# A change to a kernel

A Trainium2 kernel in raw Bass. Each change is traced through the code before it is run; then its result is given, and at the end why.

## The inputs

From the reference program:

~~~python
kernel_name = 'mk_vit_tower_d4_tok_img1024_r4_b042b9'
~~~

The reference program's inputs, by name, type and shape:

~~~text
x: float32 [16, 3, 112, 112]
L0_tok_W1: float32 [768, 256]
L0_tok_b1: float32 [256]
L0_tok_W2: float32 [256, 256]
L0_tok_b2: float32 [256]
L0_attn_Wq: float32 [512, 256]
L0_attn_Wkv_down: float32 [64, 256]
L0_attn_Wk_up: float32 [512, 64]
L0_attn_Wv_up: float32 [512, 64]
L0_attn_Wo: float32 [256, 512]
L0_ffn_Wg: float32 [256, 8]
L0_ffn_Ws1: float32 [256, 512]
L0_ffn_Ws3: float32 [256, 512]
L0_ffn_Ws2: float32 [512, 256]
L0_ffn_We1: float32 [8, 256, 512]
L0_ffn_We3: float32 [8, 256, 512]
L0_ffn_We2: float32 [8, 512, 256]
L1_attn_W1_q: float32 [64, 256]
L1_attn_W2_q: float32 [64, 256]
L1_attn_W1_k: float32 [64, 256]
L1_attn_W2_k: float32 [64, 256]
L1_attn_W_v: float32 [256, 256]
L1_attn_b_v: float32 [256]
L1_attn_W_out: float32 [256, 256]
L1_attn_b_out: float32 [256]
L1_ffn_w1: float32 [1024, 256]
L1_ffn_b1: float32 [1024]
L1_ffn_w2: float32 [256, 1024]
L1_ffn_b2: float32 [256]
L2_attn_Wq: float32 [256, 256]
L2_attn_bq: float32 [256]
L2_attn_Wk: float32 [256, 256]
L2_attn_bk: float32 [256]
L2_attn_Wv: float32 [256, 256]
L2_attn_bv: float32 [256]
L2_attn_Wo: float32 [256, 256]
L2_attn_bo: float32 [256]
L2_attn_conv_w: float32 [16, 16, 3]
L2_attn_conv_b: float32 [16]
L2_ffn_q_proj_w: float32 [128, 256]
L2_ffn_router_w: float32 [48, 128]
L2_ffn_aux_keys: float32 [1024, 128]
L2_ffn_aux_values: float32 [1024, 256]
L2_ffn_reliability_mask: float32 [1024]
L2_ffn_unc_w1: float32 [64, 256]
L2_ffn_unc_b1: float32 [64]
L2_ffn_unc_w2: float32 [1, 64]
L2_ffn_unc_b2: float32 [1]
L2_ffn_gate_w1: float32 []
L2_ffn_gate_bias: float32 []
L3_attn_Wq: float32 [256, 256]
L3_attn_Wk: float32 [256, 256]
L3_attn_Wv: float32 [256, 256]
L3_attn_Wo: float32 [256, 256]
L3_ffn_W_r: float32 [256, 256]
L3_ffn_W_k: float32 [256, 256]
L3_ffn_W_v: float32 [256, 256]
L3_ffn_mu_r: float32 [256]
L3_ffn_mu_k: float32 [256]
~~~

## The kernel

This version passes the check below. Parts that the changes do not touch are left out, as marked.

~~~python
from contextlib import ExitStack
from itertools import zip_longest
import numpy as np
import concourse.bass as bass
from concourse import mybir
ALU = mybir.AluOpType
ACT = mybir.ActivationFunctionType
AX = mybir.AxisListType
F32 = mybir.dt.float32
F16 = mybir.dt.float16
F8 = mybir.dt.float8e4
BF = mybir.dt.bfloat16
U32 = mybir.dt.uint32
P = 128
IMAGES = 16
TOK = 49
SLOT = 64
PAIR = 2
TILES = IMAGES // PAIR
LANES = 2
STEPS = TILES // LANES
# ... lines 22 to 26 left out
HEADS = 16
HD = D // HEADS
HPC = P // HD
HPAIRS = HEADS // 2
VW = HD + 1
BIG_HEADS = 8
BIG_HD = 64
BIG_D = BIG_HEADS * BIG_HD
BIG_C = BIG_D // P
# ... lines 36 to 39 left out
EXPERTS = 8
# ... lines 41 to 44 left out
GRAIN = P
SIDES = P // GRAIN
SLOT_TILES = (2 * IMAGES * TOK + EXPERTS * (GRAIN - 1)) // GRAIN * GRAIN // P
# ... lines 48 to 52 left out
LINES = 6
# ... lines 54 to 64 left out
SLOTS = 1024
# ... lines 66 to 69 left out
def done(i, lane):
    return i * LANES + (lane + 1)
# ... lines 72 to 75 left out
def spread(ap, axis, n):
    out = ap.unsqueeze(axis)
    shape = list(out.shape)
    shape[axis] = n
    return out.broadcast_to(shape)
# ... lines 81 to 85 left out
    def done(self, i, lane):
        return i * LANES + (self.base + lane + 1)
class Own:
    def __init__(self, sem):
        self.sem, self.n = sem, 0
class Chain:
    def __init__(self, eng, own):
        self.eng, self.own = eng, own
    def add(self, ins):
        self.own.n += 1
        ins.then_inc(self.own.sem, 1)
        return self.own.n
    def wait(self, n):
        self.eng.wait_ge(self.own.sem, n)
    def link(self, ins):
        self.wait(self.add(ins))
def lanes(i):
    return range(LANES) if i is not None else ()
# ... lines 104 to 111 left out
def build(nc, a, out):
    with ExitStack() as ctx:
        def sb(name, shape, dt=F32):
            return ctx.enter_context(nc.sbuf_tensor(name, shape, dt))
        def sem(name):
            return ctx.enter_context(nc.semaphore(name))
        ps = ctx.enter_context(nc.psum_tensor("ps", [P, 8, 512], F32))
        def bank(lane, k):
            return ps[:, 4 * lane + k, :]
        def banks(lane, k, n):
            return ps[:, 4 * lane + k:4 * lane + k + n, :]
# ... lines 123 to 162 left out
        ident = load("gate", "ident")
# ... lines 164 to 180 left out
        causal = load("gate", "causal")
# ... lines 182 to 196 left out
        for c in range(DC):
            loads["conv"].append((taps[c * SLOT:(c + 1) * SLOT].rearrange("p o s -> p (o s)"),
                                  a["taps"][c * HPC:(c + 1) * HPC].unsqueeze(0).broadcast_to([KWIN, HPC, HEADS * 3])))
# ... lines 200 to 221 left out
        loaded = {g: sem("loaded_" + g) for g in loads}
        def need(eng, group):
            eng.wait_ge(loaded[group], 16 * len(loads[group]))
        h = sb("h", [P, TILES, D])
        stat = sb("stat", [P, LANES, nc.vector.BN_STATS_DIM])
# ... lines 227 to 232 stand in the diff
        credit = sb("credit", [P, 1])
        spare_late = sb("spare_late", [P, LANES])
        spare_act = sb("spare_act", [P, LANES])
        xn = sb("xn", [P, LANES, D])
        xT = sb("xT", [P, LANES, DC, P])
        vbd = sb("vbd", [P, LANES, PAIR, HPAIRS, 2, VW])
        smax = sb("smax", [P, LANES, HEADS])
        rden = sb("rden", [P, LANES, HEADS])
        on = sb("on", [P, LANES, BIG_D])
        oT = sb("oT", [P, LANES, BIG_C, P])
        y = sb("y", [P, LANES, D])
        padded_words = 3300
        padded = sb("padded", [P, padded_words])
        arena_words = 13600
        arena = sb("arena", [P, arena_words])
# ... lines 248 to 256 left out
        shifted = cut.take([P, LANES, DC * PAIR, SLOT + 1])
        zeros = cut.take([P, HALF])
        zeroed = sem("zeroed")
        ones_set = sem("ones_set")
        stored = sem("stored")
# ... lines 262 to 274 left out
        norm_sems = {k: sem("norm_" + k) for k in ("stats", "veps", "rstd", "xn", "xT_psum", "xT")}
        NORMS = ("big", "experts", "lines", "quant", "conv", "memory", "rope", "mix")
        attention_sems = {k: sem("small_" + k) for k in (
# ... lines 278 to 280 left out
        room_sems = {"room": sem("room")}
        ROOMS = ("big", "lines", "quant", "conv", "memory", "rope", "mix")
        early, late_part = Own(sem("dve_early")), Own(sem("dve_late"))
        own_pool = Own(sem("pool_own"))
        def all_read(dve, room, steps=STEPS):
            dve.wait_ge(room["room"], room.base + LANES * steps + LANES)
        def norm_stats(dve, s, chain, i, src=h, into=None):
            into = meanvar if into is None else into
            for l in range(LANES):
                n = chain.add(nc.vector.bn_stats(stat[:, l], src[:, tile_of(i, l)] if src is h else src[:, l]))
            chain.wait(n)
            nc.vector.memset(spare[:], 0.0)
            for l in range(LANES):
                nc.vector.bn_aggr(into[:, l], stat[:, l]).then_inc(s["stats"], 1)
        def norm_power(pool, s, i, lane):
            pool.wait_ge(s["stats"], s.done(i, lane))
            nc.gpsimd.tensor_tensor(rstd[:, lane, 0:1], meanvar[:, lane, 1:2], eps[:, 0:1],
                                    ALU.add).then_inc(s["veps"], 1)
            pool.wait_ge(s["veps"], s.done(i, lane))
            nc.gpsimd.tensor_tensor(rstd[:, lane, 1:2], rstd[:, lane, 0:1], half_power[:, 0:1],
                                    ALU.pow).then_inc(s["rstd"], 1)
        def norm_apply(dve, s, i, lane, into=None):
            dve.wait_ge(s["rstd"], s.done(i, lane))
            nc.vector.tensor_scalar(xn[:, lane] if into is None else into[:, tile_of(i, lane)], h[:, tile_of(i, lane)], meanvar[:, lane, 0:1],
                                    rstd[:, lane, 1:2], ALU.subtract, ALU.mult).then_inc(s["xn"], 1)
        def norm_start(dve, s, chain, nxt, into=None):
# ... lines 307 to 310 left out
            if nxt is not None and nxt + 1 < STEPS:
                norm_stats(dve, s, chain, nxt + 1)
        def norm_finish(dve, s, nxt, into=None):
            if nxt is not None and nxt + 1 < STEPS:
                for l in range(LANES):
                    if into is None:
                        dve.wait_ge(s["xT_psum"], s.done(nxt, l))
                    norm_apply(dve, s, nxt + 1, l, into)
        def norm_powers(pool, s, i):
            for n in ((0, 1) if i == 0 else (i + 1,)):
                if n < STEPS:
                    for l in range(LANES):
                        norm_power(pool, s, n, l)
        def norm_turn(pe, s, i, lane, kept=None):
            pe.wait_ge(s["xn"], s.done(i, lane))
            x = xn[:, lane] if kept is None else kept[:, tile_of(i, lane)]
            for c in range(DC):
                mm = pe.transpose(bank(lane, 0)[:, c * P:(c + 1) * P], x[:, c * P:(c + 1) * P], ident[:])
# ... lines 329 to 346 left out
        def softmax_shift(dve, s, chain, sc, probs, i, lane):
            chain.link(nc.vector.tensor_reduce(smax[:, lane], sc, AX.X, ALU.max))
# ... lines 349 to 359 stand in the diff
            for q in range(HPAIRS):
                mm = pe.transpose(bank(lane, 2 + q // 4)[:, (q % 4) * P:(q % 4 + 1) * P],
                                  flat[:, q * P:(q + 1) * P], ident[:])
            mm.then_inc(s["pT_psum"], 1)
        def probs_keep(act, s, pT, i, lane):
            act.wait_ge(s["pT_psum"], s.done(i, lane))
            nc.scalar.copy(pT[:, lane].rearrange("p (g q) t -> p g (q t)", g=2), banks(lane, 2, 2)
                           ).then_inc(s["pT"], 1)
        def weigh(pe, s, pT, i, lane):
            pe.wait_ge(s["pT"], s.done(i, lane))
            pe.wait_ge(s["v"], s.done(i, lane))
            for q in range(HPAIRS):
                for b in range(PAIR):
                    mm = pe.matmul(bank(lane, 2)[SLOT * b:SLOT * (b + 1), q * 2 * VW:(q + 1) * 2 * VW],
                                   pT[:, lane, q, SLOT * b:SLOT * (b + 1)],
# ... lines 375 to 377 left out
        def normalise(dve, s, chain, bias, i, lane):
# ... lines 379 to 382 left out
            ins = nc.vector.tensor_tensor(dst, o[:, :, 0:HD], spread(rden[:, lane], 2, HD), ALU.mult)
# ... lines 384 to 387 left out
        def heads_turn(pe, s, i, lane):
            pe.wait_ge(s["on"], s.done(i, lane))
            for c in range(DC):
                mm = pe.transpose(bank(lane, 3)[:, c * P:(c + 1) * P], on[:, lane, c * P:(c + 1) * P],
                                  ident[:])
# ... lines 393 to 397 left out
        def project_out(pe, s, w, i, lane, k=2):
# ... lines 399 to 403 left out
        def residual(dve, s, room, chain, bias, i, lane, k=2):
# ... lines 405 to 410 left out
            nc.vector.tensor_tensor(h[:, n], h[:, n], src, ALU.add).then_inc(room["room"], 1)
# ... lines 412 to 414 left out
        common_in, expert_in, x_cleared = sem("common_in"), sem("expert_in"), sem("x_cleared")
# ... lines 416 to 421 left out
        def tokens_stage():
# ... lines 423 to 428 left out
            chunk_in = [sem(f"tok_chunk{g}") for g in range(PC // GROUP)]
            patches_in, hid_clear = sem("patches_in"), sem("tok_hid_clear")
            u_psum, hid_ready, y_psum, y_out = sem("tok_u"), sem("tok_hid"), sem("tok_y"), sem("tok_y_out")
# ... lines 432 to 496 left out
                nc.gpsimd.memset(credit[:], 0.0).then_inc(room_sems["room"], LANES)
            return dict(sync=sync, tensor=tensor, scalar=scalar, vector=vector, gpsimd=gpsimd, hid=(hid, hid_clear))
        def big_stage():
# ... lines 500 to 505 left out
            probs = cut.take([P, LANES, BIG_HEADS, SLOT])
            pT = cut.take([P, LANES, BIG_C, P])
            s = Shared(norm_sems, NORMS.index("big"))
            room = Shared(room_sems, ROOMS.index("big"))
            e = {k: sem("big_" + k) for k in (
# ... lines 511 to 516 left out
            def tensor(pe, before):
# ... lines 518 to 534 left out
                def steps(nxt, cur):
# ... lines 536 to 538 left out
                    for l in lanes(cur):
# ... lines 540 to 549 left out
                        mm.then_inc(e["scores"], 1)
# ... lines 551 to 579 left out
                    for l in lanes(cur):
                        pe.wait_ge(e["probs"], done(cur, l))
# ... lines 582 to 587 left out
                    for l in lanes(cur):
                        pe.wait_ge(e["pT"], done(cur, l))
# ... lines 590 to 605 left out
            def scalar(act, before):
# ... lines 607 to 612 left out
                def steps(nxt, cur):
# ... lines 614 to 623 left out
                    for l in lanes(cur):
                        act.wait_ge(e["shifted"], done(cur, l))
                        nc.scalar.activation(probs[:, l, :, 0:TOK], probs[:, l, :, 0:TOK], ACT.Exp,
                                             scale=float(BIG_HD) ** -0.5).then_inc(e["exps"], 1)
# ... lines 628 to 634 left out
                    for l in lanes(cur):
                        act.wait_ge(e["pT_psum"], done(cur, l))
                        nc.scalar.copy(pT[:, l], bank(l, 2).rearrange("p (q t) -> p q t", q=BIG_C)
                                       ).then_inc(e["pT"], 1)
# ... lines 639 to 644 left out
            def vector(dve, before):
# ... lines 646 to 651 left out
                first, second = Chain(dve, early), Chain(dve, late_part)
                def steps(nxt, cur):
# ... lines 654 to 657 left out
                    for l in lanes(cur):
                        dve.wait_ge(e["scores"], done(cur, l))
                        sc = banks(l, 2, 2)[:, :, 0:BIG_C * TOK].rearrange("p g (m k) -> p g m k", m=BIG_C)
                        mx = smax[:, l, 0:BIG_HEADS].rearrange("p (g m) -> p g m", g=2)
                        second.link(nc.vector.tensor_reduce(mx, sc, AX.X, ALU.max))
                        nc.vector.tensor_tensor(probs[:, l, :, 0:TOK].rearrange("p (m g) k -> p g m k", g=2), sc,
                                                spread(mx, 3, TOK), ALU.subtract).then_inc(e["shifted"], 1)
                    for l in lanes(cur):
# ... lines 666 to 669 left out
                        nc.vector.tensor_tensor(probs[:, l, :, 0:TOK], probs[:, l, :, 0:TOK], spread(rd, 2, TOK), ALU.mult
                                                ).then_inc(e["probs"], 1)
# ... lines 672 to 698 left out
        routed = {}
        def experts_stage():
# ... lines 701 to 709 left out
            both = cut.take([P, TILES + 1, EXPERTS], BF)
            earlier16 = cut.take([P, P], BF)
            ones16 = cut.take([P, P], BF)
# ... lines 713 to 722 left out
            slot_out = sb("slot_out", [P, 2, TILES], U32)[:]
# ... lines 724 to 727 left out
            share = sb("share", [P, 2, TILES])[:]
# ... lines 729 to 739 left out
            s = Shared(norm_sems, NORMS.index("experts"))
            e = {k: sem("moe_" + k) for k in (
                "logit_psum", "gates", "tables", "both", "rank", "slots", "owner",
# ... lines 743 to 749 stand in the diff
                with eng.Fori(0, STEPS - 1) as i:
                    through(front(i + 1, i))
            def in_half(ap, half):
# ... lines 753 to 755 left out
            def sync(sp):
                sp.wait_ge(room_sems["room"], TILES + LANES)
                for x in range(EXPERTS - 2, EXPERTS):
                    load_expert(sp, expert(x), x, expert_in)
                def fetch(i):
# ... lines 761 to 764 left out
                for i in range(AHEAD - 1):
                    fetch(i)
                sp.wait_ge(e["up"], UNITS)
                load_group(sp, "lines")
                for i in range(SLOT_TILES):
                    if i + AHEAD - 1 < SLOT_TILES:
# ... lines 771 to 777 stand in the diff
            def tensor(pe, before):
                need(pe, "gate")
# ... lines 780 to 794 left out
                for i in range(1, STEPS):
# ... lines 796 to 802 left out
                for t in range(TILES):
                    mm = pe.matmul(ps[:, 2, (t + 1) * EXPERTS:n].rearrange("p (t x) -> p t x", x=EXPERTS),
                                   ones16, spread(both[:, t], 1, TILES - t), start=False, stop=(t == TILES - 1))
# ... lines 806 to 915 left out
            def vector(dve, before):
                need(dve, "gate")
                first, second = Chain(dve, early), Chain(dve, late_part)
                def steps(nxt, cur):
# ... lines 920 to 925 left out
                    if cur is not None:
                        second.wait(late_part.n)
# ... lines 928 to 930 left out
                    if nxt is None:
                        second.wait(last)
# ... lines 933 to 956 left out
                chain.link(nc.vector.tensor_tensor(filled, spread(counts, 2, MOST), spread(grains[:, 0:MOST], 1, EXPERTS),
                                                   ALU.is_gt))
                chain.link(nc.vector.tensor_reduce(left, filled, AX.X, ALU.add))
                chain.link(nc.vector.tensor_scalar(sizes, left, float(GRAIN), None, ALU.mult))
                chain.link(nc.vector.tensor_tensor(before_it, spread(sizes, 1, EXPERTS), below[:], ALU.mult))
                chain.link(nc.vector.tensor_reduce(begin, before_it, AX.X, ALU.add))
                chain.link(nc.vector.tensor_tensor(base, ps[:, 2, 0:TILES * EXPERTS].rearrange("p (t x) -> p t x", x=EXPERTS),
                                                   spread(begin, 1, TILES), ALU.add))
                chain.link(nc.vector.tensor_tensor(picked, chosen, spread(base, 1, 2), ALU.mult))
                chain.link(nc.vector.tensor_reduce(slot, picked, AX.X, ALU.add))
# ... lines 967 to 969 left out
                chain.link(nc.vector.tensor_tensor(passed, spread(grains[0:1], 2, EXPERTS), spread(end[0:1], 1, GRAINS),
                                                   ALU.is_ge))
                chain.link(nc.vector.tensor_reduce(owner, passed, AX.X, ALU.add))
                nc.vector.tensor_scalar(owner_index, owner, float(EXPERTS - 1), None, ALU.min).then_inc(e["owner"], 1)
                for unit in range(UNITS):
                    gate_common(unit)
                def add_common(t, tiles):
                    dve.wait_ge(e["y_psum"], tiles + t + 1)
                    nc.vector.scalar_tensor_tensor(out=h[:, t], in0=ps[:, free[t], 0:D], scalar=1.0 / 3.0, in1=h[:, t],
# ... lines 979 to 981 left out
                for i in range(SLOT_TILES + 2):
                    if i < SLOT_TILES:
# ... lines 984 to 986 left out
                    if i >= 2:
                        n = i - 2
                        dve.wait_ge(e["y_psum"], EARLY + n + 1)
                        if n >= LANES:
                            dve.wait_ge(y_out[n % LANES], 16 * (n // LANES))
# ... lines 992 to 997 stand in the diff
                for i in range(STEPS):
                    norm_powers(pool, s, i)
                nc.gpsimd.tensor_copy(earlier16, earlier_rows[:]).then_inc(e["tables"], 1)
                nc.gpsimd.memset(ones16, 1.0).then_inc(e["tables"], 1)
# ... lines 1002 to 1007 stand in the diff
                    for k in range(2):
                        nc.gpsimd.indirect_dma_start(x_slots[:], bass.IndirectOffsetOnAxis(ap=slot_in[:, k, t:t + 1], axis=0),
                                                     kept[:, t], None).then_inc(e["sent"], 16)
                for k in range(LANES):
                    pool.wait_ge(y_out[k], 16 * SLOT_TILES // LANES)
# ... lines 1013 to 1028 left out
            routed["fetch"], routed["add"] = fetch_back, add_back
            return dict(sync=sync, tensor=tensor, scalar=scalar, vector=vector, gpsimd=gpsimd)
        second_words = LANES * (HEADS * (KPAD + SLOT) + HPAIRS * P)
        def small_buffers():
            cut = Carver(arena, arena_words)
            v = {
                "scores": cut.take([P, LANES, HEADS, KPAD]),
                "probs": cut.take([P, LANES, HEADS, SLOT]),
                "pT": cut.take([P, LANES, HPAIRS, P]),
                "kbd": cut.take([P, LANES, DC * PAIR * HPC * KPAD]),
                "qkT": cut.take([P, LANES, 2 * DC, P]),
            }
            v["qT"] = v["qkT"][:, :, 0:DC]
            v["kT"] = v["qkT"][:, :, DC:]
# ... lines 1043 to 1049 stand in the diff
            squares = cut.take([P, LANES, 2 * HEADS, LINES])
            norms = cut.take([P, LANES, 2 * HEADS])
            s = Shared(norm_sems, NORMS.index("lines"))
            t = Shared(attention_sems, ATTENTIONS.index("lines"))
            room = Shared(room_sems, ROOMS.index("lines"))
            e = {k: sem("line_" + k) for k in ("qk", "norm", "minors", "clamped", "scale", "lines",
                                               "lT_psum", "kT")}
            def kbd(lane):
                return v["kbd"][0:LC, lane, 0:PAIR * HEADS * TOK].rearrange(
                    "p (b h k) -> p b h k", b=PAIR, h=HEADS)
            def tensor(pe, before):
# ... lines 1061 to 1076 stand in the diff
                    yield
                    for l in lanes(nxt):
                        norm_turn(pe, s, nxt, l)
# ... lines 1080 to 1092 left out
                    for l in lanes(cur):
                        probs_turn(pe, t, probs[:, l], cur, l)
                    for l in lanes(cur):
                        weigh(pe, t, pT, cur, l)
# ... lines 1097 to 1099 left out
                    for l in lanes(nxt):
                        pe.wait_ge(e["lines"], done(nxt, l))
                        for g in range(2):
                            mm = pe.transpose(bank(l, 1)[0:LC, g * P:(g + 1) * P],
                                              lines[:, l, g * HEADS:(g + 1) * HEADS].rearrange("p h c -> p (h c)"),
                                              ident[:])
# ... lines 1106 to 1110 left out
                return rounds(pe, steps, before)
            def scalar(act, before):
                need(act, "lines")
# ... lines 1114 to 1125 stand in the diff
                    for l in lanes(nxt):
                        act.wait_ge(e["clamped"], done(nxt, l))
                        nc.scalar.activation(norms[:, l], norms[:, l], ACT.Sqrt).then_inc(e["scale"], 1)
# ... lines 1129 to 1137 left out
                    for l in lanes(nxt):
                        values_keep(act, t, nxt, cur, l)
                return rounds(act, steps, before)
# ... lines 1141 to 1170 stand in the diff
                        first.link(nc.vector.tensor_tensor(squares[:, l], lines[:, l], lines[:, l], ALU.mult))
                        nc.vector.tensor_reduce(norms[:, l], squares[:, l], AX.X, ALU.add).then_inc(e["norm"], 1)
                        dve.wait_ge(e["norm"], done(nxt, l))
                        first.link(nc.vector.tensor_scalar(norms[:, l], norms[:, l], 1e-24, None, ALU.max))
                        nc.vector.reciprocal(norms[:, l], norms[:, l]).then_inc(e["clamped"], 1)
                    yield
                    for l in lanes(cur):
                        normalise(dve, t, second, bv1, cur, l)
                    yield
                    for l in lanes(nxt):
                        dve.wait_ge(e["scale"], done(nxt, l))
                        first.add(nc.vector.tensor_tensor(squares[:, l, HEADS:], lines[:, l, HEADS:, ::-1],
                                                          spread(norms[:, l, HEADS:], 2, LINES), ALU.mult))
                        first.link(nc.vector.tensor_tensor(lines[:, l, 0:HEADS], lines[:, l, 0:HEADS],
                                                           spread(norms[:, l, 0:HEADS], 2, LINES), ALU.mult))
# ... lines 1186 to 1198 stand in the diff
            def gpsimd(pool):
                need(pool, "lines")
                chain = Chain(pool, own_pool)
                routed["fetch"](pool, 0)
# ... lines 1203 to 1209 stand in the diff
                        chain.link(nc.gpsimd.tensor_tensor(outer[:, l], spread(p[:, 0], 3, 4), spread(p[:, 1], 2, 4),
                                                           ALU.mult))
                        o = outer[:, l]
                        at = 0
                        for r in range(3):
                            ins = nc.gpsimd.tensor_tensor(lines[:, l, :, at:at + 3 - r], o[:, :, r, r + 1:4],
                                                          o[:, :, r + 1:4, r], ALU.subtract)
                            at += 3 - r
# ... lines 1218 to 1230 stand in the diff
            w8 = cut.take([P, QC, D], F8)
            b16 = cut.take([P, D], F16)
            y16 = cut.take([P, LANES, D], F16)
            s = Shared(norm_sems, NORMS.index("quant"))
            room = Shared(room_sems, ROOMS.index("quant"))
            e = {k: sem("quant_" + k) for k in ("up", "h_lo", "h_hi", "w8", "y_psum")}
# ... lines 1237 to 1284 left out
            def vector(dve, before):
                need(dve, "quant")
                first, second = Chain(dve, early), Chain(dve, late_part)
# ... lines 1288 to 1334 left out
        def conv_stage():
            v, cut = small_buffers()
            scores, probs, pT = v["scores"], v["probs"], v["pT"]
# ... lines 1338 to 1343 left out
            e = {k: sem("conv_" + k) for k in ("clear", "band", "qT", "kpad",
                                               "raw_psum", "raw")}
            def kbd(lane, c):
                n = PAIR * HPC * KPAD
                return v["kbd"][:, lane, c * n:(c + 1) * n].rearrange("p (b k h) -> p b k h", b=PAIR, h=HPC)
            def tensor(pe, before):
                need(pe, "conv")
                def steps(nxt, cur):
                    for l in lanes(cur):
# ... lines 1353 to 1362 left out
                        mm.then_inc(t["scores"], 1)
# ... lines 1364 to 1392 left out
                    for l in lanes(nxt):
                        pe.wait_ge(t["kbd_lo"], t.done(nxt, l))
                        pe.wait_ge(t["kbd_hi"], t.done(nxt, l))
# ... lines 1396 to 1434 left out
            def block_keys(eng, i, l, c, name):
                eng.wait_ge(e["kpad"], after(i))
                (nc.vector if name == "kbd_lo" else nc.gpsimd).tensor_tensor(
                    kbd(l, c), spread(kpad[:, l, c], 3, HPC), spread(spread(head_mask[:], 1, KPAD), 1, PAIR),
                    ALU.mult).then_inc(t[name], 1)
            def vector(dve, before):
# ... lines 1441 to 1449 left out
                first, second = Chain(dve, early), Chain(dve, late_part)
                def steps(nxt, cur):
# ... lines 1452 to 1455 left out
                    for l in lanes(cur):
                        dve.wait_ge(t["scores"], t.done(cur, l))
# ... lines 1458 to 1463 left out
                        second.wait(n)
# ... lines 1465 to 1503 left out
        def memory_stage():
            cut = Carver(arena, arena_words)
            scores = cut.take([P, LANES, SLOTS])
# ... lines 1507 to 1522 left out
            e = {k: sem("mem_" + k) for k in (
# ... lines 1524 to 1535 left out
            def tensor(pe, before):
# ... lines 1537 to 1551 left out
                def steps(a, b, c):
# ... lines 1553 to 1559 left out
                    for l in lanes(b):
# ... lines 1561 to 1569 left out
                        mm.then_inc(e["scores"], 1)
# ... lines 1571 to 1604 left out
            def scalar(act, before):
# ... lines 1606 to 1609 left out
                def steps(a, b, c):
                    if a == 0:
                        act.wait_ge(e["rk_psum"], 1)
                        nc.scalar.mul(rkT[0:RDP].rearrange("p (g n) -> p g n", g=2), banks(0, 0, 2)[0:RDP],
                                      float(RD) ** -0.5).then_inc(e["rk"], 1)
# ... lines 1615 to 1636 left out
            def vector(dve, before):
                need(dve, "memory")
                first, second = Chain(dve, early), Chain(dve, late_part)
# ... lines 1640 to 1654 left out
                def steps(a, b, c):
# ... lines 1656 to 1660 left out
                    for l in lanes(b):
                        dve.wait_ge(e["scores"], done(b, l))
                        scored = banks(l, 2, 2).rearrange("p g n -> p (g n)")
                        nc.vector.memset(spare_late[:, l:l + 1], 0.0)
                        n = second.add(nc.vector.max(top[:, l], scored))
                        second.wait(n)
                        second.add(nc.vector.tensor_scalar(lowest[:, l:l + 1], top[:, l, 0:1], -1.0, None, ALU.mult))
                        nc.vector.match_replace(rest[:, l], top[:, l], scored, MASKED).then_inc(e["rest"], 1)
                    yield
                    if a == 0:
# ... lines 1671 to 1673 left out
                        first.wait(early.n)
# ... lines 1675 to 1697 left out
                    if a is not None and a + 1 < STEPS:
# ... lines 1699 to 1701 left out
                        first.wait(early.n)
                    if a == STEPS - 1:
                        first.wait(early.n)
# ... lines 1705 to 1708 left out
                chain.link(nc.vector.tensor_tensor(doubt, doubt, spread(uw2[:], 1, TILES), ALU.mult))
                nc.vector.tensor_reduce(learned, doubt, AX.X, ALU.add).then_inc(e["learned"], 1)
                dve.wait_ge(e["mean"], 1)
                chain.link(nc.vector.tensor_reduce(mean, bank(0, 0)[:, 0:TILES], AX.X, ALU.add))
# ... lines 1713 to 1739 left out
            def gpsimd(pool):
                for i in range(STEPS):
                    norm_powers(pool, s, i)
                    for l in range(LANES):
                        pool.wait_ge(s["xn"], s.done(i, l))
                        nc.gpsimd.tensor_tensor(h[:, tile_of(i, l)], h[:, tile_of(i, l)], xn[:, l], ALU.add
                                                ).then_inc(e["added"], 1)
# ... lines 1747 to 1753 stand in the diff
            t = Shared(attention_sems, ATTENTIONS.index("rope"))
            room = Shared(room_sems, ROOMS.index("rope"))
            e = {k: sem("rope_" + k) for k in ("turned", "qkT_psum", "kT")}
            def kbd(lane, c):
                n = PAIR * HPC * TOK
                return v["kbd"][:, lane, c * n:(c + 1) * n].rearrange("p (b h k) -> p b h k", b=PAIR, h=HPC)
            def tensor(pe, before):
# ... lines 1761 to 1775 stand in the diff
                    yield
                    for l in lanes(nxt):
                        norm_turn(pe, s, nxt, l)
# ... lines 1779 to 1792 left out
                    for l in lanes(cur):
                        probs_turn(pe, t, probs[:, l], cur, l)
                    for l in lanes(cur):
                        weigh(pe, t, pT, cur, l)
# ... lines 1797 to 1803 left out
                    for l in lanes(nxt):
                        pe.wait_ge(e["turned"], done(nxt, l))
                        for k in range(2 * DC):
                            mm = pe.transpose(bank(l, 1)[:, k * P:(k + 1) * P], turned[:, l, k * P:(k + 1) * P], ident[:])
# ... lines 1808 to 1813 left out
            def scalar(act, before):
                need(act, "rope")
                def steps(nxt, cur):
# ... lines 1817 to 1819 left out
                    for l in lanes(cur):
                        softmax_exp(act, t, probs[:, l, :, 0:TOK], float(HD) ** -0.5, cur, l)
                    for l in lanes(cur):
                        probs_keep(act, t, pT, cur, l)
# ... lines 1824 to 1835 left out
            def block_keys(eng, i, l, c, name):
                eng.wait_ge(e["kT"], done(i, l))
                (nc.vector if name == "kbd_lo" else nc.gpsimd).tensor_tensor(
                    kbd(l, c), spread(images(v["kT"][:, l, c]), 2, HPC),
                    spread(spread(head_mask[:], 2, TOK), 1, PAIR), ALU.mult).then_inc(t[name], 1)
            def vector(dve, before):
                need(dve, "rope")
                clear_probs(dve, probs)
                first, second = Chain(dve, early), Chain(dve, late_part)
                def steps(nxt, cur):
                    if nxt is None:
                        all_read(dve, room, steps=STEPS - 1)
                    norm_start(dve, s, first, nxt)
# ... lines 1849 to 1860 stand in the diff
                        qk = bank(l, 1).rearrange("p (h d) -> p h d", d=HD)
                        first.add(nc.vector.tensor_tensor(turned[:, l].rearrange("p (h d) -> p h d", d=HD), qk,
                                                          spread(rcos[:], 1, 2 * HEADS), ALU.mult))
                        pairs = bank(l, 1).rearrange("p (h d j) -> p h d j", d=HD // 2, j=2)
                        first.link(nc.vector.tensor_tensor(
                            swapped[:, l].rearrange("p (h d j) -> p h d j", d=HD // 2, j=2), pairs[:, :, :, ::-1],
                            spread(rsin[:].rearrange("p (d j) -> p d j", j=2), 1, 2 * HEADS), ALU.mult))
# ... lines 1868 to 1870 left out
                    for l in lanes(cur):
                        normalise(dve, t, second, None, cur, l)
                    yield
                    for l in lanes(nxt):
                        block_keys(dve, nxt, l, 0, "kbd_lo")
                    yield
                    norm_finish(dve, s, nxt)
                    for l in lanes(cur):
                        residual(dve, t, room, second, None, cur, l, 1)
# ... lines 1880 to 1882 left out
            def gpsimd(pool):
                need(pool, "rope")
                for i in range(STEPS):
                    norm_powers(pool, s, i)
                    for l in range(LANES):
                        block_keys(pool, i, l, 1, "kbd_hi")
            return dict(tensor=tensor, scalar=scalar, vector=vector, gpsimd=gpsimd)
        def mix_stage():
# ... lines 1891 to 1902 left out
            e = {k: sem("mix_" + k) for k in ("shifted", "r", "k", "r_psum", "k_psum", "opened", "kact",
# ... lines 1904 to 1949 left out
            def scalar(act, before):
                def steps(nxt, cur):
                    for l in lanes(nxt):
                        act.wait_ge(s["xT_psum"], s.done(nxt, l))
                        nc.scalar.copy(shifted[:, l, :, 1:], bank(l, 0)[:, 0:D].rearrange("p (q t) -> p q t", t=SLOT)
                                       ).then_inc(e["shifted"], 1)
# ... lines 1956 to 1968 left out
            def vector(dve, before):
# ... lines 1970 to 1973 left out
                first = Chain(dve, early)
                def steps(nxt, cur):
# ... lines 1976 to 1978 left out
                    for l in lanes(nxt):
                        dve.wait_ge(e["shifted"], done(nxt, l))
# ... lines 1981 to 2041 left out
def lay_out(x):
# ... lines 2043 to 2060 left out
    causal = np.zeros((P, TOK), f)
# ... lines 2062 to 2136 left out
~~~

## The check

Each version is built for the chip and then run in the instruction-level simulator with its race detector on. The run must end, and the outputs must be finite and agree with the reference within bounds. A version can fail by a data race, a semaphore race, a deadlock, NaN or inf, wrong values, a read of memory that it has not written, or a refusal by the build. The simulator fills memory that was never written with NaN and refuses most reads of bytes that still belong to an earlier tile.

## Change 1, to the kernel above

~~~diff
--- before.py
+++ after.py
@@ -227,6 +227,9 @@
         meanvar = sb("meanvar", [P, LANES, 2])
         rstd = sb("rstd", [P, LANES, 2])
         half_power = sb("half_power", [P, 1])
+        ident16 = sb("ident16", [P, P], BF)
+        causal16 = sb("causal16", [P, HPC, TOK], BF)
+        masks = sem("masks")
         eps = sb("eps", [P, 1])
         one = sb("one", [P, 1])
         spare = sb("spare", [P, LANES])
@@ -349,11 +352,20 @@
             nc.vector.tensor_tensor(probs, sc, spread(smax[:, lane], 2, TOK),
                                     ALU.subtract).then_inc(s["shifted"], 1)
         def softmax_exp(act, s, probs, scale, i, lane):
-            act.wait_ge(s["shifted"], s.done(i, lane))
+            act.wait_ge(s["shifted"], s.done(i, lane) - TILES)
             nc.scalar.activation(probs, probs, ACT.Exp, scale=scale).then_inc(s["probs"], 1)
         def clear_probs(dve, probs):
             chain = Chain(dve, early)
             chain.link(nc.vector.memset(probs, 0.0))
+        def put_mask(pe, lane):
+            pe.wait_ge(masks, 2)
+            for g in range(2):
+                pe.matmul(bank(lane, 2 + g)[:, 0:HPC * TOK], ident16[:], causal16[:].rearrange("p h k -> p (h k)"),
+                          start=True, stop=False)
+        def scored(lane):
+            return banks(lane, 2, 2)[:, :, 0:HPC * TOK].rearrange("p g (h k) -> p g h k", h=HPC)
+        def by_group(ap):
+            return ap.rearrange("p (g h) k -> p g h k", g=2)
         def probs_turn(pe, s, probs, i, lane):
             pe.wait_ge(s["probs"], s.done(i, lane))
             flat = probs.rearrange("p h k -> p (h k)")
@@ -743,7 +755,7 @@
                 "sent", "xg_psum", "xgT", "up", "silu", "made", "madeT_psum", "madeT", "y_psum", "y")}
             xg_in = [sem(f"moe_xg_in{k}") for k in range(AHEAD)]
             y_out = [sem(f"moe_y_out{k}") for k in range(LANES)]
-            free = (1, 2, 3, 4, 5, 6, 7, 0)
+            free = (1, 0, 4, 2, 3, 5, 6, 7)
             got = [sem(f"moe_got{i}") for i in range(STEPS)]
             def opening(eng, front, before):
                 through(zip_longest(before, front(0, None)))
@@ -771,7 +783,7 @@
                         fetch(i + AHEAD - 1)
                     sp.wait_ge(e["y"], EARLY + i + 1)
                     sp.dma_start(y_slots[i * P:(i + 1) * P], y[:, i % LANES]).then_inc(y_out[i % LANES], 16)
-                for i in range(2):
+                for i in range(3):
                     sp.wait_ge(got[i], 16 * 2 * LANES)
                 for g in LATE:
                     load_group(sp, g)
@@ -992,6 +1004,8 @@
                         nc.vector.tensor_copy(y[:, n % LANES], ps[:, 1, 0:D]).then_inc(e["y"], 1)
                 for t in range(EARLY, TILES):
                     add_common(t, SLOT_TILES)
+                    if t == TILES - 3:
+                        routed["add"](dve, chain, 0)
                 dve.wait_ge(e["y"], SLOT_TILES + TILES)
             def gpsimd(pool):
                 need(pool, "gate")
@@ -1002,6 +1016,8 @@
                 nc.gpsimd.memset(both[:, TILES], 0.0).then_inc(e["tables"], 1)
                 pads = hidden.rearrange("p f t (b s) -> p (f t b) s", b=PAIR)[:, :, TOK:SLOT]
                 nc.gpsimd.memset(pads, 0.0).then_inc(e["tables"], 1)
+                nc.gpsimd.tensor_copy(ident16[:], ident[:]).then_inc(masks, 1)
+                nc.gpsimd.tensor_copy(causal16[:], spread(causal[:], 1, HPC)).then_inc(masks, 1)
                 pool.wait_ge(e["slots"], 2)
                 pool.wait_ge(x_cleared, 16)
                 for t in range(TILES):
@@ -1043,7 +1059,7 @@
             return v, cut
         def lines_stage():
             v, cut = small_buffers()
-            scores, probs, pT = v["scores"], v["probs"], v["pT"]
+            probs, pT = v["probs"], v["pT"]
             flat = cut.take([P, LANES, D])
             outer = cut.take([P, LANES, 2 * HEADS, 4, 4])
             lines = cut.take([P, LANES, 2 * HEADS, LINES])
@@ -1061,16 +1077,18 @@
                 need(pe, "lines")
                 def steps(nxt, cur):
                     for l in lanes(cur):
+                        if cur == 0:
+                            pe.wait_ge(room["room"], room.done(cur, l))
+                        put_mask(pe, l)
+                    for l in lanes(cur):
                         pe.wait_ge(t["kbd_lo"], t.done(cur, l))
                         pe.wait_ge(t["kbd_hi"], t.done(cur, l))
-                        if cur == 0:
-                            pe.wait_ge(room["room"], room.done(cur, l))
                         for g in range(2):
                             for b in range(PAIR):
                                 mm = pe.matmul(bank(l, 2 + g)[SLOT * b:SLOT * (b + 1), 0:HPC * TOK],
                                                v["qT"][0:LC, l, 0, SLOT * b:SLOT * (b + 1)],
                                                kbd(l)[:, b, g * HPC:(g + 1) * HPC].rearrange("p h k -> p (h k)"),
-                                               start=True, stop=True)
+                                               start=False, stop=True)
                         mm.then_inc(t["scores"], 1)
                     for l in lanes(cur):
                         pe.wait_ge(t["v"], t.done(cur, l))
@@ -1114,12 +1132,14 @@
                 def steps(nxt, cur):
                     for l in lanes(nxt):
                         norm_keep(act, s, nxt, l)
+                    for l in lanes(cur):
+                        act.wait_ge(t["scores"], t.done(cur, l))
+                        nc.scalar.activation(by_group(probs[:, l, :, 0:TOK]), scored(l), ACT.Exp,
+                                             scale=float(LINES) ** -0.5).then_inc(t["probs"], 1)
                     for l in lanes(nxt):
                         act.wait_ge(t["qk_psum"], t.done(nxt, l))
                         nc.scalar.copy(flat[:, l], bank(l, 1)[:, 0:D]).then_inc(e["qk"], 1)
                     yield
-                    for l in lanes(cur):
-                        softmax_exp(act, t, probs[:, l, :, 0:TOK], float(LINES) ** -0.5, cur, l)
                     for l in lanes(cur):
                         probs_keep(act, t, pT, cur, l)
                     yield
@@ -1141,30 +1161,24 @@
             def block_keys(eng, t, i, l, b, name):
                 eng.wait_ge(e["kT"], done(i, l))
                 keys = v["kT"][0:LC, l, 0, SLOT * b:SLOT * b + TOK]
-                (nc.vector if name == "kbd_lo" else nc.gpsimd).tensor_tensor(
+                nc.vector.tensor_tensor(
                     kbd(l)[:, b], spread(keys, 1, HEADS), spread(line_mask[:], 2, TOK),
                     ALU.mult).then_inc(t[name], 1)
             def vector(dve, before):
                 need(dve, "lines")
-                clear_probs(dve, probs)
                 first, second = Chain(dve, early), Chain(dve, late_part)
                 def steps(nxt, cur):
                     if nxt is None:
                         all_read(dve, room, steps=STEPS - 1)
                     if nxt == 0:
-                        routed["add"](dve, first, 0)
                         norm_stats(dve, s, first, 0)
                         for l in lanes(nxt):
                             norm_apply(dve, s, nxt, l)
-                    yield
-                    for l in lanes(cur):
-                        dve.wait_ge(t["scores"], t.done(cur, l))
-                        sc = scores[:, l, :, 0:TOK]
-                        second.link(nc.vector.tensor_tensor(
-                            sc.rearrange("p (g h) k -> p g h k", g=2),
-                            banks(l, 2, 2)[:, :, 0:HPC * TOK].rearrange("p g (h k) -> p g h k", h=HPC),
-                            spread(spread(causal[:], 1, HPC), 1, 2), ALU.add))
-                        softmax_shift(dve, t, second, sc, probs[:, l, :, 0:TOK], cur, l)
+                        clear_probs(dve, probs)
+                    if nxt is not None and nxt + 1 < STEPS:
+                        routed["add"](dve, first, nxt + 1)
+                        norm_stats(dve, s, first, nxt + 1)
+                    yield
                     yield
                     for l in lanes(nxt):
                         dve.wait_ge(e["minors"], done(nxt, l))
@@ -1186,13 +1200,11 @@
                         nc.vector.tensor_copy(lines[:, l, HEADS:], squares[:, l, HEADS:]).then_inc(e["lines"], 1)
                     for l in lanes(nxt):
                         block_keys(dve, t, nxt, l, 0, "kbd_lo")
-                    yield
-                    if nxt is not None and nxt + 1 < STEPS:
-                        routed["add"](dve, first, nxt + 1)
-                        norm_stats(dve, s, first, nxt + 1)
+                        block_keys(dve, t, nxt, l, 1, "kbd_hi")
+                    yield
+                    norm_finish(dve, s, nxt)
                     for l in lanes(cur):
                         residual(dve, t, room, second, bo1, cur, l, 1)
-                    norm_finish(dve, s, nxt)
                     if nxt is None:
                         all_read(dve, room)
                 return rounds(dve, steps, before)
@@ -1203,7 +1215,11 @@
                 routed["fetch"](pool, 1)
                 for l in range(LANES):
                     norm_power(pool, s, 0, l)
+                routed["fetch"](pool, 2)
                 for i in range(STEPS):
+                    if i + 1 < STEPS:
+                        for l in range(LANES):
+                            norm_power(pool, s, i + 1, l)
                     for l in range(LANES):
                         pool.wait_ge(e["qk"], done(i, l))
                         p = flat[:, l].rearrange("p (s h c) -> p s h c", s=2, c=4)
@@ -1218,13 +1234,8 @@
                             if r < 2:
                                 chain.add(ins)
                         ins.then_inc(e["minors"], 1)
-                    for l in range(LANES):
-                        block_keys(pool, t, i, l, 1, "kbd_hi")
-                    if i < 2:
-                        routed["fetch"](pool, 2 + i)
-                    if i + 1 < STEPS:
-                        for l in range(LANES):
-                            norm_power(pool, s, i + 1, l)
+                    if i == 0:
+                        routed["fetch"](pool, 3)
             return dict(tensor=tensor, scalar=scalar, vector=vector, gpsimd=gpsimd)
         def quant_stage():
             cut = late
@@ -1747,7 +1758,7 @@
             return dict(tensor=tensor, scalar=scalar, vector=vector, gpsimd=gpsimd)
         def rope_stage():
             v, cut = small_buffers()
-            scores, probs, pT = v["scores"], v["probs"], v["pT"]
+            probs, pT = v["probs"], v["pT"]
             turned = cut.take([P, LANES, 2 * D])
             swapped = cut.take([P, LANES, 2 * D])
             s = Shared(norm_sems, NORMS.index("rope"))
@@ -1761,15 +1772,17 @@
                 need(pe, "rope")
                 def steps(nxt, cur):
                     for l in lanes(cur):
+                        if cur == 0:
+                            pe.wait_ge(room["room"], room.done(cur, l))
+                        put_mask(pe, l)
+                    for l in lanes(cur):
                         pe.wait_ge(t["kbd_lo"], t.done(cur, l))
                         pe.wait_ge(t["kbd_hi"], t.done(cur, l))
-                        if cur == 0:
-                            pe.wait_ge(room["room"], room.done(cur, l))
                         for c in range(DC):
                             for b in range(PAIR):
                                 mm = pe.matmul(bank(l, 2 + c)[SLOT * b:SLOT * (b + 1), 0:HPC * TOK],
                                                v["qT"][:, l, c, SLOT * b:SLOT * (b + 1)],
-                                               kbd(l, c)[:, b].rearrange("p h k -> p (h k)"), start=True, stop=True)
+                                               kbd(l, c)[:, b].rearrange("p h k -> p (h k)"), start=False, stop=True)
                         mm.then_inc(t["scores"], 1)
                     for l in lanes(cur):
                         pe.wait_ge(t["v"], t.done(cur, l))
@@ -1849,12 +1862,10 @@
                     yield
                     for l in lanes(cur):
                         dve.wait_ge(t["scores"], t.done(cur, l))
-                        sc = scores[:, l, :, 0:TOK]
-                        second.link(nc.vector.tensor_tensor(
-                            sc.rearrange("p (g h) k -> p g h k", g=2),
-                            banks(l, 2, 2)[:, :, 0:HPC * TOK].rearrange("p g (h k) -> p g h k", h=HPC),
-                            spread(spread(causal[:], 1, HPC), 1, 2), ALU.add))
-                        softmax_shift(dve, t, second, sc, probs[:, l, :, 0:TOK], cur, l)
+                        second.link(nc.vector.tensor_reduce(smax[:, l].rearrange("p (g h) -> p g h", g=2), scored(l), AX.X, ALU.max))
+                        nc.vector.tensor_tensor(by_group(probs[:, l, :, 0:TOK]), scored(l),
+                                                spread(smax[:, l].rearrange("p (g h) -> p g h", g=2), 3, TOK),
+                                                ALU.subtract).then_inc(t["shifted"], 1)
                     yield
                     for l in lanes(nxt):
                         dve.wait_ge(t["qk_psum"], t.done(nxt, l))
~~~

### Trace

1. The diff, in order.
- New `ident16` [128,128] BF, `causal16` [128,8,49] BF and semaphore `masks`. With `HPC * TOK` = 392, that adds 256 + 784 = 1040 bytes a partition.
- `softmax_exp` waits `TILES` (8) lower on `shifted`. New helpers `put_mask` and `scored` cover banks 2 and 3 of a lane; `by_group` only rearranges what it is given.
- Experts: `free` is reordered; SP waits for three `got` semaphores; DVE runs `routed["add"](dve, chain, 0)` at t = 5; Pool fills the BF masks.
- Lines PE: mask first, scores with `start=False`. Lines ACT: Exp straight from PSUM. Lines DVE: no shift, both key blocks, earlier add and stats, `norm_finish` before `residual`. Lines Pool: earlier fetches and powers, no key block.
- Rope: mask by PE, reduce and subtract straight from PSUM.

2. Mask tables. Pool writes both after `need(pool, "gate")`, and both `ident` and `causal` are loaded by group "gate". Each copy increments `masks` once; PE waits for 2, the full total. The matmul takes two BF operands and writes fp32 PSUM in 392 columns, under one bank of 512. Closed by `pe.wait_ge(masks, 2)`.

3. Accumulation. Could the score matmul overwrite the mask, or clear it? `put_mask` starts each bank over all 128 partitions and columns 0:392. The Trainium skill's PSUM page says such a matmul clears the bank's bits on its quadrants and sets those of its columns; a later one without the flag adds. The two b halves cover partitions 0:64 and 64:128 with `start=False`, so neither clears the other's quadrants. Lane 0 uses ps banks 2,3 and lane 1 banks 6,7. PE order is mask, then scores. The values are right.

4. Early mask against old readers of banks 2 and 3. At cur = 0 PE first waits `room.done(0,l)`, as the old score matmul did. At cur = 1, bank 2 was last read by `normalise` on DVE; PE's `heads_turn` waited for `on`, which follows that read. Bank 3 carries the `heads_turn` output, whose keeper and the projection's wait stand in omitted lines, but the projection needs the kept copy. The lines and rope residuals use k = 1. Exp's read of banks 2,3 is followed by `pe.wait_ge(s["probs"], ...)` in `probs_turn`; rope's subtraction precedes Exp. The mask is not early for any printed reader.

5. Count on `shifted`. Lines no longer increments it, so 8 increments vanish. Conv and rope still add 8 each. If lines has index 0 in `ATTENTIONS` (the tuple is left out), conv at (0,0) waits 8 + 1 - 8 = 1 and rope waits 16 + 1 - 8 = 9. Both match. Big uses its own semaphore. Lines' ACT still increments `probs` 8 times, so the later bases of that semaphore hold.

6. Exp without the max. Lines are normalised by Sqrt of the reciprocal square sum, so scores are small. Masked entries go to zero if the constant is large and negative. Would a padding row sum to zero? `causal = np.zeros((P, TOK), f)` starts at zero, and the filling lines are left out. A causal token row keeps its diagonal. No inf is shown.

7. Cleared probs. `clear_probs` moves behind the first `norm_apply`. ACT's first write waits for scores(0); those wait for `kbd_lo`, issued after the clear's linked wait. The tail 49:64 is zero before `probs_turn`. Rewriting probs at cur = 1 comes after ACT's own wait on `pT_psum` for 0, hence after PE's reading. Closed.

8. `kbd` overwrite. DVE no longer waits for scores. Can keys for step 1 land while PE reads keys of step 0? Both writes wait `e["kT"]` for 1; that follows PE's transposes of lines 1 and ACT's copy. PE issues scores 0 ahead of those transposes, and the TensorE page has matmuls complete in program order. Closed. `kbd_hi` gets its 8 from DVE instead of Pool, so the totals stand.

9. Fetches. SP waits got 0, 1, 2; Pool issues all three without needing the LATE loads in the printed code. Pool: fetch 0, fetch 1, power 0, fetch 2. If fetch buffers alternate, fetch 2 must follow add 0: `norm_power(0)` waits for stats 0, issued after add 0. Fetch 3 must follow add 1: `norm_power(1)` opens i = 0 and waits for stats 1, after add 1. DVE adds 1, 2 and 3 at nxt = 0, 1, 2, with every fetch available. At nxt = 3 nothing is added. No cycle.

10. Add 0 inside experts. DVE waits there for got 0, which needs Pool's fetch after the `y_out` totals. Those need only `e["y"]` up to EARLY + SLOT_TILES, which DVE has passed at t = 5. Pool's wait on "lines" is supplied after `e["up"]`. No printed cycle. Tiles 0 and 1 have had `add_common` by then. Whether tile 1's is ordered before the add depends on `EARLY` and `add_back`, both left out.

11. `free`. The new tuple remains a permutation of 0..7, and DVE reads by the same index. The PE writer in the omitted region and its guards cannot be tested. Lines' first `norm_turn` waits for xn, issued after DVE's final wait for `SLOT_TILES + TILES`, so all common banks are read by then.

12. rstd and meanvar. Stats 1 come after `norm_apply` 0 in DVE order; stats 2 at nxt = 1 come after `norm_finish` applied 1. Pool writes rstd only after the stats wait. `norm_finish` at nxt = 0 waits for rstd 1, which Pool produces before its minors. Closed without a deadlock.

13. Bank 1. Before, `residual` stood ahead of `norm_finish`, so xn for the next step implied bank 1 had been read. Now `norm_finish(1)` can release PE's `norm_turn`, and the next qk matmul targets bank 1 while `residual(0)` still reads it. Is there another order? Scores wait for `kbd_lo`, issued before residual; the v and xT waits concern ACT. None covers it. Only a `room` wait in the omitted qk lines would. Rope already has `norm_finish` ahead of a k = 1 residual over the same bank, so its qk path must carry a guard; whether lines carries it too is not printed. This stays the open point.

14. ACT order. ACT at step (1,0): norm_keep 1, Exp 0, qk keep 1. PE issues scores 0, then norm_turn 1, then qk 1, with no wait on Exp before those. DVE's `normalise(0)` waits further down. No cycle.

15. Rope operands. The reduce takes one PSUM input; the subtract takes one PSUM input plus SBUF `smax`, which the PSUM page allows. The reduce is linked before the subtract. Legal.

16. Weighing. No printed line yields a definite fault. The riskiest new access is the lines qk write to bank 1 beside the reordered residual, then tile 1's add in experts. The new mask writes are closed for the printed readers. A pass is the forecast, with a data race as the main alternative.

Verdict before the run: it passes the check (chance of passing: 64 in 100).

### Result

The version failed with a data race.

~~~text
RaceCondition: Single-core race (core 0)
READ(h) without proper synchronization with prior op WRITE(h) which is DVE instruction #247, but this READ is only synchronized with DVE instructions through #246.
Prior Instruction I-6568 : DVE TensorScalarPtr wait:S[moe_y_psum]>=22 out=[dt.float32@h_set+256:[[2048, 128], [1, 256]]] in=[dt.float32@ps_set:[[4096, 128], [1, 256]], 0.3333333333333333, dt.float32@h_set+256:[[2048, 128], [1, 256]]] op0=AluOpType.mult reverse0=False op1=AluOpType.add reverse1=False apply_transpose=False is_tensor_scalar_addr=False is_scalar_tensor_tensor=True is_tensor_tensor_scan=False negate_second_output=False  update:S[moe_y]++1
Current Instruction I-6579 : DVE TensorScalarPtr out=[dt.float32@h_set+256:[[2048, 128], [1, 256]]] in=[dt.float32@experts_set+20736:[[24576, 128], [1, 256]], dt.float32@share_set+1:[[16, 128], [1, 1]], dt.float32@h_set+256:[[2048, 128], [1, 256]]] op0=AluOpType.mult reverse0=False op1=AluOpType.add reverse1=False apply_transpose=False is_tensor_scalar_addr=False is_scalar_tensor_tensor=True is_tensor_tensor_scan=False negate_second_output=False  update:S[dve_early]++1
~~~

## Trying a fix

Step 10 left this order open. `h_set+256` is tile 1: I-6568 is `add_common(1, SLOT_TILES)`, whose wait is 20 + 1 + 1 = 22 and which increments `moe_y`; I-6579 is the new `routed["add"]`. DVE needs a completion wait before it.

~~~diff
--- before.py
+++ after.py
@@ -1006,4 +1006,5 @@
                     add_common(t, SLOT_TILES)
                     if t == TILES - 3:
+                        dve.wait_ge(e["y"], SLOT_TILES + t + 1)
                         routed["add"](dve, chain, 0)
                 dve.wait_ge(e["y"], SLOT_TILES + TILES)
~~~

After t = 5, `y` has 20 slot copies and six common adds: 26, exactly the new count. All are earlier DVE instructions, so the wait ends and covers tile 1; the last two increments follow it. Lines adds stand behind the wait for 28. The main risk is a second fault in lines, hidden so far: bank 1 beside the reordered `residual`, whose guard is not printed. Chance of passing: 80 in 100.

The patched version passed the check.

The run confirms that the added wait gives the missing order, and the patched version was not run on a chip. It cures the fault and keeps every line of the change. The count of 26 also waits for the adds of t = 2 to 5. No race was reported at bank 1; what guards it stands in left-out lines.

## Why change 1 failed

The message rests on this rule: issue order on DVE alone does not complete a write for a later DVE read. The Trainium skill's VectorE page agrees. Before the change, `routed["add"]` ran in the lines stage, behind `dve.wait_ge(e["y"], SLOT_TILES + TILES)`. That page measured that one intervening DVE op removes the stale read, and four common adds intervene, so harm on a chip is unlikely, though not run.

The trace in hindsight. Step 10 fell short: "Tiles 0 and 1 have had `add_common` by then" speaks of issue only, and the doubt about tile 1 was left open as resting on `EARLY` and `add_back`. The printed code held evidence for that doubt, though no proof, since both stand in left-out lines. The final wait for `SLOT_TILES + TILES` stands after the new call, and it was what ordered every common add before the old one. Slot results are read from `ps[:, 1, 0:D]`, the bank of `free[0]`, which hints that tile 0 alone is added early and tile 1 falls in this loop, with no wait on `e["y"]` before the call.

Step 11 used that same final wait to close the bank question without asking what else it had protected. Step 16 ranked tile 1's add below the bank 1 doubt of step 13 and forecast a pass. The patched version keeps the order of `norm_finish` and `residual` that step 13 doubted, and no race was reported there.

To carry over. When a read of a buffer is moved ahead of a wait, find another wait or an explicit drain, before its new place, that covers the last write of the bytes it reads, since DVE program order does not count as one.
